# A change to a kernel

A Trainium2 kernel in raw Bass. Each change is traced through the code before it is run; then its result is given, and at the end why.

## The inputs

From the reference program:

~~~python
kernel_name = 'mk_cond_resid_d1_seqx_r2_4b7b71'
_drawn_inputs = setup_inputs
def setup_inputs(seed: int=0):
    np.random.seed(seed)
    _w = jnp.asarray
    def _rec_inputs():
        import jax
        import jax.numpy as jnp
        _rk = jax.random.key(seed)
        x = -0.000125 + 0.9999 * jax.random.normal(jax.random.fold_in(_rk, 1), (16, 512, 512), jnp.float32)
        _lenS = 512 - jax.random.randint(jax.random.fold_in(_rk, 7), (16,), 0, max(1, 512 // 4) + 1, jnp.int32)
        _lenS2 = 512 - jax.random.randint(jax.random.fold_in(_rk, 8), (16,), 0, max(1, 512 // 4) + 1, jnp.int32)
        itok_B_0_7 = jax.random.randint(jax.random.fold_in(_rk, 11), (16,), 0, 8, jnp.int32)
        return (x, itok_B_0_7)
    x, itok_B_0_7 = _rec_inputs()
    def _L0_cond_setup():
        import jax, jax.numpy as jnp
        import numpy as np
        IN, HID, OUT, PART, E = (512, 2048, 512, 128, 8)
        B, N = (16, 1024)
        key = jax.random.key(seed)
        ks = jax.random.split(key, 8)
        s1 = 1.0 / np.sqrt(IN)
        s2 = 1.0 / np.sqrt(HID)
        return {'x': jax.random.normal(ks[0], (B, N, IN), dtype=jnp.float32), 'indices': jax.random.randint(ks[1], (B,), 0, E, dtype=jnp.int64), 'W1': jax.random.uniform(ks[2], (IN, HID), jnp.float32, -s1, s1), 'b1': jax.random.uniform(ks[3], (HID,), jnp.float32, -s1, s1), 'W2': jax.random.uniform(ks[4], (HID, OUT - PART), jnp.float32, -s2, s2), 'b2': jax.random.uniform(ks[5], (OUT - PART,), jnp.float32, -s2, s2), 'We': jax.random.uniform(ks[6], (E, HID, PART), jnp.float32, -s2, s2), 'be': jax.random.uniform(ks[7], (E, PART), jnp.float32, -s2, s2)}
    _L0_cond_all = _L0_cond_setup()
    _L0_cond_in = {k: v for k, v in _L0_cond_all.items() if k in ('W1', 'b1', 'W2', 'b2', 'We', 'be')}
    del _L0_cond_all
    return {'x': x, 'itok_B_0_7': itok_B_0_7, 'L0_cond_W1': _L0_cond_in['W1'], 'L0_cond_b1': _L0_cond_in['b1'], 'L0_cond_W2': _L0_cond_in['W2'], 'L0_cond_b2': _L0_cond_in['b2'], 'L0_cond_We': _L0_cond_in['We'], 'L0_cond_be': _L0_cond_in['be']}
def setup_inputs(seed=0):
    import zlib
    import numpy as np
    out = dict(_drawn_inputs(seed))
    spreads = {}
    factors = {'L0_cond_b1': 6.363, 'L0_cond_b2': 4.872, 'L0_cond_be': 8.0}
    for name, (base, spread) in spreads.items():
        noise = np.random.default_rng([zlib.crc32(name.encode()), seed]).standard_normal(out[name].shape)
        drawn = base * np.exp(spread * noise) if base else spread * noise
        out[name] = jnp.asarray(drawn.astype(out[name].dtype))
    for name, factor in factors.items():
        out[name] = (out[name] * factor).astype(out[name].dtype)
    return out
~~~

## The kernel

This version passes the check below. Parts that the changes do not touch are left out, as marked.

~~~python
from contextlib import ExitStack
import concourse.bass as bass
from concourse import mybir
P = 128
B, N, IN, HID, OUT = 16, 512, 512, 2048, 512
PART, E = 128, 8
SHARED = OUT - PART
NH = N // 2
KC = IN // P
KH = KC // 2
HT = HID // P
OT = OUT // P
ST = SHARED // P
D = 4
C = HT // D
OPS = 7
# ... lines 17 to 23 stand in the diff
BF16 = mybir.dt.bfloat16
ALU = mybir.AluOpType
ACT = mybir.ActivationFunctionType
AX = mybir.AxisListType
P1, P2, P6, P5, P7, P4, P3 = range(OPS)
W_OP = {P1: 0, P2: 1, P4: 2, P6: 3, P3: 4, P5: 5, P7: 6}
A_OP = ((0, 1), (3, 2))
T_OF = {P6: 0, P5: 1, P7: 2, P4: 3}
T_READY = {P5: 1, P6: 2, P7: 3, P4: 4}
BANK_A, BANK_B = range(2)
BANK = {P1: BANK_A, P2: BANK_B, P6: BANK_A, P5: BANK_B, P7: BANK_A, P4: BANK_A, P3: BANK_B}
OPENS = (P1, P2, P5)
W2_BLOCK = {P1: (0, 0), P2: (0, 1), P4: (1, 1)}
W2_SUM = {P6: 0, P3: 1, P5: 2, P7: 3}
H_BLOCK = {P1: (0, 0), P2: (1, 0), P3: (1, 1), P5: (0, 0), P7: (0, 1), P4: (1, 0), P6: (1, 1)}
Q_PLACE = {P1: (0, 0), P2: (0, 1), P6: (1, 0), P5: (1, 1), P7: (2, 0), P4: (2, 1), P3: (3, 0)}
# ... lines 40 to 46 stand in the diff
def build(nc, x, idx, w1, w2, w2p, we, b1, b2, be, out):
    with ExitStack() as ctx:
        def sb(name, shape, dt):
            return ctx.enter_context(nc.sbuf_tensor(name, shape, dt))
        def sem(name):
            return ctx.enter_context(nc.semaphore(name))
        w1_hi = sb("w1_hi", [P, D, OPS, KH, 2, P], F16)
        w1_lo = sb("w1_lo", [P, D, OPS, KH, 2, P], F16)
        w2_hi = sb("w2_hi", [P, D, C, SHARED], F16)
# ... lines 56 to 60 left out
        x_raw = sb("x_raw", [P, 2, KC, N], F32)
# ... lines 62 to 65 left out
        kept = sb("kept", [P, 3, 2, NH], F32)
# ... lines 67 to 69 left out
        b1_sb = sb("b1_sb", [P, HT], F32)
        b2_sb = sb("b2_sb", [P, ST], F32)
        be_sb = sb("be_sb", [P, 2], F32)
        ones = sb("ones", [P, N // 2], BF16)
        gelu_warm = sb("gelu_warm", [P, 1], F32)
        w_max = sb("w_max", [P, 2 * D + 1], BF16)
        first_x_max = sb("first_x_max", [P, KC], BF16)
# ... lines 77 to 86 left out
        w1_scale = sb("w1_scale", [P, D], F32)
# ... lines 88 to 91 left out
        scale = sb("scale", [P, 2, 2], F32)
        inv = sb("inv", [P, 2, 2], F32)
        undo1 = sb("undo1", [P, 2, D], F32)
        undo2 = sb("undo2", [P, 2, 2], F32)
        banks = ctx.enter_context(nc.psum_tensor("banks", [P, 2, 2, NH], F32))
        out_ps = ctx.enter_context(nc.psum_tensor("out_ps", [P, 2, N], F32))
        q_ps = ctx.enter_context(nc.psum_tensor("q_ps", [P, 4, 2, NH], F32))
        tops = q_ps[:, 3, 1]
        w1_tops, w2_tops, first_x_tops = tops[:, 0:D], tops[:, D:2 * D], tops[:, 2 * D:2 * D + KC]
        x_tops, e_tops = tops[:, 12:14], tops[:, 14:15]
# ... lines 102 to 107 stand in the diff
        e_loaded = sem("e_loaded")
        b1_loaded = sem("b1_loaded")
        b2_loaded = sem("b2_loaded")
        out_stored = [sem(f"out_stored{o}") for o in range(OT)]
        ones_set = sem("ones_set")
        first_x_max_done = sem("first_x_max_done")
        first_x_all_done = sem("first_x_all_done")
        x_max_read = sem("x_max_read")
        x_max_done = sem("x_max_done")
        x_all_done = sem("x_all_done")
        w1_max_done = sem("w1_max_done")
        w1_all_done = sem("w1_all_done")
# ... lines 120 to 123 left out
        first_step = sem("first_step")
# ... lines 125 to 128 left out
        w1_scaled = sem("w1_scaled")
# ... lines 130 to 139 left out
        w1_hi_done = sem("w1_hi_done")
        w1_lo_done = sem("w1_lo_done")
        w2_hi_done = sem("w2_hi_done")
        w2_lo_done = sem("w2_lo_done")
# ... lines 144 to 153 left out
        first_l1_done = sem("first_l1_done")
        first_gelu_done = sem("first_gelu_done")
# ... lines 156 to 171 left out
        def place(r, part):
            return h_ring[:, r, part].rearrange("p a n -> p (a n)").bitcast(F32)
        def w1_raw(d):
            if d == 2:
                return x_raw[:, 1].rearrange("p k n -> p (k n)")
            if d == 3:
                return t_sum[:, :, :, :].rearrange("p a k n -> p (a k n)")
            return place(d, 1)
        s_sum = place(1, 1)
        w2_s_sum = t_sum[:, :, :, :].rearrange("p a k n -> p (a k n)").rearrange("p (g k n) -> p g k n", g=2, k=4)
        def w2_raw(d):
# ... lines 183 to 189 stand in the diff
            if i in T_OF:
                return t_sum[:, T_OF[i]]
            return {P1: x_block(par, 0, 0), P2: x_block(par, 1, 0), P3: x_block(par, 1, 1)}[i]
# ... lines 193 to 198 stand in the diff
            return t[:, d, a:a + n].rearrange("p a k j c -> p (a k j c)")
        def plain(b):
            return isinstance(b, int) and b < PLAIN
        def group_free(engine, b, d):
            if d < D - 1:
                engine.wait_ge(l2_done, (D - 1) * b + d + 1)
            elif plain(b):
# ... lines 206 to 222 left out
        def _(sp):
# ... lines 224 to 226 left out
            def load_w1(d):
                sp.dma_start(w1_raw(d), w1[d]).then_inc(w1_loaded[d], 16)
            def load_w2(d):
                sp.dma_start(w2_raw(d), w2[d]).then_inc(w2_loaded[d], 16)
            def load_expert(b, par, after=None):
                e = sp.value_load(idx[0:1, bass.ds(b, 1)], min_val=0, max_val=E - 1)
                if after is not None:
                    sp.wait_ge(e_lo_done, after)
# ... lines 235 to 238 left out
            def store(b, par, o):
                sp.wait_ge(out_ready[o], b + 1)
                sp.dma_start(out[bass.ds(b, 1), o].rearrange("a p n -> (a p) n"),
                             x_raw[:, par, o]).then_inc(out_stored[o], 16)
            def reload_x(b, par, k):
                sp.wait_ge(out_stored[k], 16 * (b - 1))
                load_x(b, par, k)
            def reload_w1(d):
                if d > 0:
                    sp.wait_ge(s_lo_done, d)
                sp.dma_start(s_sum, w1[d]).then_inc(w1_reloaded, 16)
            def reload_w2(half):
                if half == 0:
                    sp.wait_ge(x_lo_done, 2 * OPS)
                else:
                    sp.wait_ge(w2_s_lo_done, 1)
                sp.dma_start(w2_s_sum, w2p[half]).then_inc(w2_reloaded, 16)
            def turn(b, par):
# ... lines 257 to 261 left out
                store(b, par, 3)
                reload_x(b + 2, par, 2)
                reload_x(b + 2, par, 3)
# ... lines 265 to 283 stand in the diff
            load_expert(1, 1, D)
            reload_w1(1)
# ... lines 286 to 300 left out
            with sp.Fori(0, B // 2 - 3) as pair:
                for par in (1, 0):
# ... lines 303 to 309 stand in the diff
        @block.scalar
        def _(act):
            def first_x_split(k):
                act.wait_ge(x_scaled, 1)
                nc.scalar.activation(first_x[0][:, k], x_raw[:, 0, k], ACT.Copy,
                                     scale=scale[:, 0, 0:1]).then_inc(first_x_hi, 1)
            def x_split(b, par, i):
                if i in T_OF:
                    act.wait_ge(t_added, 4 * (b - 1) + T_READY[i])
                if isinstance(b, int) and b == 1:
                    act.wait_ge(first_l1_done, HT)
                else:
                    act.wait_ge(l1_done, OPS * (strassen(b, 0) - 1) + i + 1)
                act.wait_ge(x_scaled, b + 1)
# ... lines 324 to 331 stand in the diff
                act.wait_ge(first_l1_done, C * d + C)
                nc.scalar.activation(flat(w1_hi, d, 3, 4), s_sum, ACT.Copy,
                                     scale=w1_scale[:, d:d + 1]).then_inc(s_hi_done, 1)
            def h_split(b, par, d):
                if isinstance(b, int) and b == 0:
                    act.wait_ge(first_h_scaled, 1)
                    act.wait_ge(first_gelu_done, C * d + C)
                else:
                    act.wait_ge(gelu_done, strassen(b, d) + 1)
                h_free(act, b, d)
                nc.scalar.activation(h_ring[:, d % 2, 0, 0], u[:, d % 2].rearrange("p c n -> p (c n)"), ACT.Copy,
                                     scale=scale[:, par, 1:2]).then_inc(h_hi_done, 1)
            def ht_split(b, par, d):
# ... lines 345 to 347 left out
                nc.scalar.activation(h_ring[:, d % 2, 1, 0], u[:, d % 2].rearrange("p c n -> p (c n)"), ACT.Copy,
                                     scale=scale[:, par, 1:2]).then_inc(ht_hi_done, 1)
# ... lines 350 to 354 left out
            def q_keep(b, par):
# ... lines 356 to 360 left out
                nc.scalar.activation(u_mix[:, :], q_ps[:, 0, 0], ACT.Copy, scale=undo2[:, par, 0:1]).then_inc(q_kept, 1)
            def w2_split(d):
                act.wait_ge(w2_scaled, 1)
                nc.scalar.activation(w2_hi[:, d].rearrange("p c n -> p (c n)"), w2_raw(d), ACT.Copy,
                                     scale=w2_scale[:, :]).then_inc(w2_hi_done, 1)
            def e_split(b, d):
                act.wait_ge(e_scaled, b + 1)
                if not (isinstance(b, int) and b == 0):
                    if d < D - 1 or plain(b - 1):
                        group_free(act, b - 1, d)
                    else:
                        act.wait_ge(o_summed, 2 * (b - 1 - PLAIN) + 2)
                nc.scalar.activation(e_hi[:, d].rearrange("p c n -> p (c n)"), e_raw[:, d], ACT.Copy,
                                     scale=e_scale[:, :]).then_inc(e_hi_done, 1)
            def residual(b, par):
                if isinstance(b, int) and b == 0:
                    act.wait_ge(first_x_lo, KC)
                    act.wait_ge(b2_loaded, 16)
                else:
                    act.wait_ge(x_lo_done, OPS * b)
                act.wait_ge(e_loaded, 32 * (b + 1))
                for o in range(OT):
                    bias = b2_sb[:, o:o + 1] if o < ST else be_sb[:, par:par + 1]
                    done = nc.scalar.activation(x_raw[:, par, o], x_raw[:, par, o], ACT.Identity, bias=bias)
                done.then_inc(residual_done, 1)
            def keep(b, d, k):
                s = strassen(b, d)
# ... lines 388 to 394 stand in the diff
            def first_gelu(d, c):
                n = C * d + c
                act.wait_ge(first_l1_done, n + 1)
# ... lines 398 to 404 stand in the diff
                act.wait_ge(c22_added, s + 1)
                for j in range(2):
                    t = to[:, 2 + j, NH:]
                    nc.scalar.activation(t, t, ACT.Gelu, scale=un, bias=b1_sb[:, C * d + 2 + j:C * d + 3 + j])
                act.wait_ge(l1_done, OPS * s + P4 + 1)
                u_free(act, b, d)
                for j in range(2):
                    done = nc.scalar.activation(to[:, 2 + j, :NH], banks[:, BANK_A, j], ACT.Gelu, scale=un,
                                                bias=b1_sb[:, C * d + 2 + j:C * d + 3 + j])
                done.then_inc(c21_read, 1)
            def last_gelus(b, par, d):
# ... lines 416 to 418 left out
                for j in range(2):
                    done = nc.scalar.activation(to[:, j], to[:, j], ACT.Gelu, scale=un,
                                                bias=b1_sb[:, C * d + j:C * d + j + 1])
                done.then_inc(gelu_done, 1)
            def batch(b, par, last=False, sums=False, w2_s=False):
# ... lines 424 to 476 left out
                if not last:
                    x_split(b + 1, 1 - par, P5)
                    x_split(b + 1, 1 - par, P7)
                last_gelus(b, par, 3)
                if isinstance(b, int) and b == 1:
                    x_split(b + 1, 1 - par, P4)
                    x_split(b + 1, 1 - par, P3)
            act.wait_ge(ones_set, 1)
# ... lines 485 to 522 stand in the diff
                batch(2 * pair + 3, 1)
                batch(2 * pair + 4, 0)
            batch(B - 1, 1, last=True)
            h_split(B - 1, 1, 3)
            ht_split(B - 1, 1, 3)
            q_keep(B - 1, 1)
        @block.vector
        def _(dve):
            def top(to, of):
                return nc.vector.tensor_reduce(to, of, AX.X, ALU.max, apply_absolute_value=True)
            def power(of, e, to_inv, to_scale, high, step, base):
                nc.vector.tensor_scalar(e, of.bitcast(I32), EXP_MASK, None, ALU.bitwise_and).then_inc(step, 1)
                dve.wait_ge(step, base + 1)
                nc.vector.tensor_scalar(to_inv.bitcast(I32), e, EXP_MIN, -float(high << 23), ALU.max, ALU.add
                                        ).then_inc(step, 1)
                dve.wait_ge(step, base + 2)
                return nc.vector.tensor_scalar(to_scale.bitcast(I32), to_inv.bitcast(I32), -1.0, float(254 << 23),
                                               ALU.mult, ALU.add)
            def split_lo(to, of, s, hi):
                return nc.vector.scalar_tensor_tensor(to, of, s, hi, ALU.mult, ALU.subtract)
            def first_x_top(k):
                dve.wait_ge(first_x_loaded[k], 16)
                top(first_x_max[:, k:k + 1], x_raw[:, 0, k]).then_inc(first_x_max_done, 1)
# ... lines 546 to 548 left out
            def x_top(b, par, loads):
                dve.wait_ge(x_loaded[par], 64 * loads)
                top(x_max[:, 0:1], x_raw[:, par].rearrange("p k n -> p (k n)")).then_inc(x_max_read, 1)
                dve.wait_ge(x_max_read, b)
                h_top(b)
            def e_top(b):
                dve.wait_ge(e_loaded, 32 * (b + 1))
# ... lines 556 to 561 stand in the diff
                top(w_max[:, D + d:D + d + 1], w2_raw(d)).then_inc(w2_max_done, 1)
            def x_scales(b, par):
                base = 2 * b - 2
                dve.wait_ge(x_all_done, b + 1)
                nc.vector.tensor_scalar(exps[:, :], x_tops.bitcast(I32), EXP_MASK, None, ALU.bitwise_and
                                        ).then_inc(x_step, 1)
                dve.wait_ge(x_step, base + 1)
                nc.vector.tensor_scalar(inv[:, par].bitcast(I32), exps[:, :], EXP_MIN, -float(TOP_SUMS << 23),
                                        ALU.max, ALU.add).then_inc(x_step, 1)
                dve.wait_ge(x_step, base + 2)
                nc.vector.tensor_scalar(scale[:, par].bitcast(I32), inv[:, par].bitcast(I32), -1.0, float(254 << 23),
                                        ALU.mult, ALU.add)
                nc.vector.tensor_scalar(undo1[:, par], w1_inv[:, :], inv[:, par, 0:1], None, ALU.mult
                                        ).then_inc(x_scaled, 1)
# ... lines 576 to 580 left out
            def first_x_scale():
                dve.wait_ge(first_x_all_done, 1)
                nc.vector.tensor_reduce(first_top[:, :], first_x_tops, AX.X, ALU.max).then_inc(first_step, 1)
# ... lines 584 to 597 stand in the diff
                nc.vector.tensor_scalar(h_slope[:, :], w1_top_all[:, :], float(KC), None, ALU.mult)
                dve.wait_ge(b1_loaded, 16)
                top(h_base[:, :], b1_sb[:, :])
                dve.wait_ge(first_x_max_done, KC)
                nc.vector.tensor_reduce(x_max[:, 0:1], first_x_max[:, :], AX.X, ALU.max).then_inc(first_step, 1)
# ... lines 603 to 609 stand in the diff
            def w2_scales():
                base = 2 * D + 7
                dve.wait_ge(w2_all_done, 1)
                nc.vector.tensor_reduce(w2_top_all[:, :], w2_tops, AX.X, ALU.max).then_inc(first_step, 1)
                dve.wait_ge(first_step, base + 1)
                power(w2_top_all[:, :], w_exps[:, :], out_inv[:, 0:1], w2_scale[:, :], TOP_SUMS, first_step, base + 1
                      ).then_inc(w2_scaled, 1)
            def first_x_split(k):
                dve.wait_ge(first_x_hi, k + 1)
                split_lo(first_x[1][:, k], x_raw[:, 0, k], scale[:, 0, 0:1], first_x[0][:, k]).then_inc(first_x_lo, 1)
            def add_t(b, par):
# ... lines 621 to 627 stand in the diff
                    dve.wait_ge(x_lo_done, OPS * (b - 1))
                nc.vector.tensor_tensor(t_sum[:, 1], b12, b11, ALU.subtract).then_inc(t_added, 1)
                dve.wait_ge(t_added, base + 1)
                nc.vector.tensor_tensor(t_sum[:, 0], b22, t_sum[:, 1], ALU.subtract).then_inc(t_added, 1)
                nc.vector.tensor_tensor(t_sum[:, 2], b22, b12, ALU.subtract).then_inc(t_added, 1)
                dve.wait_ge(t_added, base + 2)
                nc.vector.tensor_tensor(t_sum[:, 3], b21, t_sum[:, 0], ALU.subtract).then_inc(t_added, 1)
            def x_split(b, par, i):
# ... lines 636 to 648 stand in the diff
                dve.wait_ge(s_added, base + 2)
                nc.vector.tensor_tensor(a11, a22, a11, ALU.subtract).then_inc(s_added, 1)
                dve.wait_ge(s_added, base + 3)
                nc.vector.tensor_tensor(a12, a12, a11, ALU.subtract).then_inc(s_added, 1)
            def s_split(d):
                dve.wait_ge(s_hi_done, d + 1)
                split_lo(flat(w1_lo, d, 3, 4), s_sum, w1_scale[:, d:d + 1], flat(w1_hi, d, 3, 4)
                         ).then_inc(s_lo_done, 1)
            def w2_split(d):
                dve.wait_ge(w2_hi_done, d + 1)
                split_lo(w2_lo[:, d].rearrange("p c n -> p (c n)"), w2_raw(d), w2_scale[:, :],
                         w2_hi[:, d].rearrange("p c n -> p (c n)")).then_inc(w2_lo_done, 1)
            def e_split(b, d):
                dve.wait_ge(e_hi_done, D * b + d + 1)
                split_lo(e_lo[:, d].rearrange("p c n -> p (c n)"), e_raw[:, d], e_scale[:, :],
                         e_hi[:, d].rearrange("p c n -> p (c n)")).then_inc(e_lo_done, 1)
            def h_split(b, d, par):
                dve.wait_ge(h_hi_done, D * b + d + 1)
                split_lo(h_ring[:, d % 2, 0, 1], u[:, d % 2].rearrange("p c n -> p (c n)"), scale[:, par, 1:2],
                         h_ring[:, d % 2, 0, 0]).then_inc(h_lo_done, 1)
            def add_ht(b, d):
# ... lines 670 to 672 left out
                base = 4 * (D * (b - PLAIN) + d)
                dve.wait_ge(h_lo_done, D * b + d + 1)
                nc.vector.tensor_tensor(b11, b12, b11, ALU.subtract).then_inc(ht_added, 1)
                dve.wait_ge(ht_added, base + 1)
                nc.vector.tensor_tensor(b12, b22, b12, ALU.subtract).then_inc(ht_added, 1)
                dve.wait_ge(ht_added, base + 2)
                nc.vector.tensor_tensor(b22, b22, b11, ALU.subtract).then_inc(ht_added, 1)
                dve.wait_ge(ht_added, base + 3)
# ... lines 681 to 687 left out
            def add_w2_s(half):
                a11, a12, a22, a21 = (w2_s_sum[:, :, k] for k in range(4))
                base = 4 * half
                dve.wait_ge(w2_reloaded, 16 * half + 16)
                nc.vector.tensor_tensor(a22, a21, a22, ALU.add).then_inc(w2_s_added, 1)
                dve.wait_ge(w2_s_added, base + 1)
                nc.vector.tensor_tensor(a21, a11, a21, ALU.subtract).then_inc(w2_s_added, 1)
                dve.wait_ge(w2_s_added, base + 2)
                nc.vector.tensor_tensor(a11, a22, a11, ALU.subtract).then_inc(w2_s_added, 1)
                dve.wait_ge(w2_s_added, base + 3)
                nc.vector.tensor_tensor(a12, a12, a11, ALU.subtract).then_inc(w2_s_added, 1)
            def w2_s_split(half):
                dve.wait_ge(w2_s_hi_done, half + 1)
                hi, lo = (w2_sums[:, a, 2 * half:2 * half + 2].rearrange("p d k j c -> p (d k j c)") for a in (0, 1))
                split_lo(lo, w2_s_sum.rearrange("p g k n -> p (g k n)"), w2_scale[:, :], hi).then_inc(w2_s_lo_done, 1)
            def c11(b, d):
                s = strassen(b, d)
                dve.wait_ge(copies_done, 3 * s + 1)
                dve.wait_ge(l1_done, OPS * s + P2 + 1)
# ... lines 707 to 709 left out
            def c22(b, d):
                s = strassen(b, d)
                dve.wait_ge(l1_done, OPS * s + P5 + 1)
# ... lines 713 to 715 left out
            def c12(b, d):
                s = strassen(b, d)
                dve.wait_ge(l1_done, OPS * s + P3 + 1)
# ... lines 719 to 730 left out
            def mix(b, par, bank):
# ... lines 732 to 740 left out
                dve.wait_ge(q_summed, 4 * k + bank + 1)
                if bank == 0:
                    dve.wait_ge(residual_done, b + 1)
                    dve.wait_ge(q_kept, k + 1)
                    take(c11, P2, c11).then_inc(q_taken, 1)
                    dve.wait_ge(q_taken, 4 * k + 1)
                    nc.vector.tensor_tensor(c11, c11, u_mix[:, :], ALU.add).then_inc(q_mixed, 1)
                elif bank == 1:
                    dve.wait_ge(q_mixed, 5 * k + 1)
                    take(u_mix[:, :], P6, u_mix[:, :]).then_inc(q_mixed, 1)
                    dve.wait_ge(q_mixed, 5 * k + 2)
                    dve.wait_ge(out_ready[0], b)
                    take(w_mix[:, :], P5, u_mix[:, :]).then_inc(q_taken, 1)
                elif bank == 2:
                    dve.wait_ge(q_taken, 4 * k + 2)
                    take(c22, P7, c22).then_inc(q_mixed, 1)
                    take(u_mix[:, :], P7, u_mix[:, :]).then_inc(q_mixed, 1)
                    take(c21, P4, c21).then_inc(q_taken, 1)
# ... lines 759 to 762 left out
                else:
                    take(c12, P3, c12).then_inc(q_taken, 1)
                    dve.wait_ge(q_taken, 4 * k + 4)
                    nc.vector.tensor_tensor(c12, c12, w_mix[:, :], ALU.add).then_inc(out_ready[0], 1)
            def batch(b, par, loads=None, sums=False, w2_s=False):
# ... lines 768 to 833 left out
                if loads is not None:
                    x_split(b + 1, 1 - par, P1)
                    x_split(b + 1, 1 - par, P2)
                c12(b, 3)
                if loads is not None:
                    for i in (P6, P5, P7):
                        x_split(b + 1, 1 - par, i)
                if isinstance(b, int) and b == 1:
                    x_split(b + 1, 1 - par, P4)
                    x_split(b + 1, 1 - par, P3)
            nc.vector.memset(ones[:, :], 1.0).then_inc(ones_set, 1)
# ... lines 845 to 893 stand in the diff
                batch(2 * pair + 3, 1, pair + 2)
                batch(2 * pair + 4, 0, pair + 3)
            batch(B - 1, 1)
# ... lines 897 to 905 stand in the diff
        def _(pe):
            def product(ps, hi, lo, v_hi, v_lo, start, stop):
# ... lines 908 to 923 stand in the diff
                                   w1_lo[:, d, op, kc, j], first_x[0][:, k], first_x[1][:, k], k == 0, k == KC - 1)
                last.then_inc(first_l1_done, 1)
            def layer1(b, d, i):
                s = strassen(b, d)
                begun = not (isinstance(b, int) and s == 0)
# ... lines 929 to 934 stand in the diff
                    pe.wait_ge(x_lo_done, OPS * (b - 1) + i + 1)
                if i == P1 and begun:
                    pe.wait_ge(c21_read, s)
                if i == P2 and begun:
                    pe.wait_ge(c12_added, s)
                if i == P5:
                    pe.wait_ge(c11_added, s + 1)
                if i == P6:
# ... lines 943 to 949 left out
                for j in range(2):
                    for k in range(KH):
                        last = product(banks[:, BANK[i], j], w1_hi[:, d, W_OP[i], k, j], w1_lo[:, d, W_OP[i], k, j],
                                       x_hi[:, i, k], x_lo[:, i, k], i in OPENS and j == 0 and k == 0,
                                       j == 1 and k == KH - 1)
                last.then_inc(l1_done, 1)
            def plain_unit(b, d, o, c):
                first, last = d == 0 and c == 0, d == D - 1 and c == C - 1
                if o == ST and c == 0:
# ... lines 959 to 964 stand in the diff
                    hi, lo = e_hi[:, d, c], e_lo[:, d, c]
                v = slice(c * N, (c + 1) * N)
                ps = q_ps[:, o].rearrange("p j n -> p (j n)") if o < 2 else out_ps[:, o - 2]
                done = product(ps, hi, lo, h_ring[:, d % 2, 0, 0, v], h_ring[:, d % 2, 0, 1, v], first, last)
                if last:
                    done.then_inc(plain_summed if plain(b) else o_summed, 1)
                return done
            def product_unit(b, d, i):
                bank, n = Q_PLACE[i]
                if d == 0 and n == 0:
                    if not (isinstance(b, int) and b == PLAIN):
                        pe.wait_ge(q_taken, 4 * (b - 1 - PLAIN) + bank + 1)
                    elif bank < 2:
                        pe.wait_ge(out_ready[bank], b)
# ... lines 979 to 982 left out
                for j in range(2):
# ... lines 984 to 988 left out
                    at = (2 * k + j) * N + t * NH
                    done = product(q_ps[:, bank, n], hi, lo, h_ring[:, d % 2, part, 0, at:at + NH],
                                   h_ring[:, d % 2, part, 1, at:at + NH], d == 0 and j == 0 and i in Q_OPENS,
                                   d == D - 1 and j == 1)
# ... lines 993 to 1003 stand in the diff
                    end = sum(Q_UNITS) - 1
                    if unit == 0:
                        pe.wait_ge(h_lo_done, D * b + d + 1)
                    if unit == 2:
                        pe.wait_ge(ht_lo_done, D * (b - PLAIN) + d + 1)
                        if isinstance(b, int) and b == PLAIN:
                            pe.wait_ge(w2_s_lo_done, d // 2 + 1)
                    if unit < 6:
                        done = product_unit(b, d, (P1, P2, P6, P5, P7, P4)[unit])
                    elif unit < end:
                        done = plain_unit(b, d, 2 + (unit - 6) // C, (unit - 6) % C)
                    else:
                        if d == 0:
                            pe.wait_ge(e_scaled, b + 1)
                        elif isinstance(b, int) and b == B - 1:
                            pass
                        elif d == 1:
                            pe.wait_ge(x_scaled, b + 2)
                        elif d == D - 1:
                            pe.wait_ge(e_scaled, b + 2)
                        done = product_unit(b, d, P3)
                if unit == end and d < D - 1:
                    done.then_inc(l2_done, 1)
            def total(to, of, start=True):
                return nc.tensor.matmul(to, ones[:, :P], of, start=start, stop=True, skip_group_check=True)
            def w1_total(a, n):
                pe.wait_ge(w1_max_done, a + n)
                total(w1_tops[:, a:a + n], w_max[:, a:a + n]).then_inc(w1_all_done, n)
            def x_total(b):
                pe.wait_ge(x_max_done, b + 1)
                total(x_tops, x_max[:, :], isinstance(b, int) and b <= PLAIN).then_inc(x_all_done, 1)
            def e_total(b):
                pe.wait_ge(e_max_done, b + 1)
                total(e_tops, e_max[:, :], isinstance(b, int) and b <= PLAIN).then_inc(e_all_done, 1)
            def step(b, d, last=False):
                b2, d2 = (b, d - LAG) if d >= LAG else (b - 1, d - LAG + D)
                unit = 0
                for i in range(OPS):
                    layer1(b, d, i)
                    if d == D - 1 and i == P6 and not last:
                        x_total(b + 1)
                    for _ in range((UNITS if plain(b2) else Q_UNITS)[i]):
                        layer2(b2, d2, unit)
                        unit += 1
# ... lines 1048 to 1086 stand in the diff
            with pe.Fori(3, B - 1) as b:
                for d in range(D):
# ... lines 1089 to 1097 stand in the diff
    from concourse.bass_utils import run_bass_kernel_spmd
    w1 = np.asarray(L0_cond_W1).reshape(2, KH, P, 2, D, 2, P)
    w1 = w1.transpose(4, 2, 3, 0, 1, 5, 6)
    w1 = w1[:, :, (0, 0, 1, 1), (0, 1, 1, 0)]
# ... lines 1102 to 1129 left out
~~~

## The check

Each version is built for the chip and then run in the instruction-level simulator with its race detector on. The run must end, and the outputs must be finite and agree with the reference within bounds. A version can fail by a data race, a semaphore race, a deadlock, NaN or inf, wrong values, a read of memory that it has not written, or a refusal by the build. The simulator fills memory that was never written with NaN and refuses most reads of bytes that still belong to an earlier tile.

## Change 1, to the kernel above

~~~diff
--- before.py
+++ after.py
@@ -17,7 +17,7 @@
 BLOCK = KH * 2 * P
 LAG = 2
 PLAIN = 2
-WARM, WARM_MORE, WARM_LAST = 46, 44, 34
+WARM = 44
 F32 = mybir.dt.float32
 F16 = mybir.dt.float16
 I32 = mybir.dt.int32
@@ -40,7 +40,7 @@
 Q_OPENS = (P1, P6, P7, P3)
 UNITS = (2, 2, 2, 2, 3, 3, 2)
 Q_UNITS = (2, 2, 2, 2, 3, 2, 2)
-RING = 3
+RING = 4
 EXP_MASK = 0x7F800000
 EXP_MIN = float(27 << 23)
 TOP_SUMS, TOP = 12, 14
@@ -102,6 +102,7 @@
         x_loaded = [sem("x_loaded_even"), sem("x_loaded_odd")]
         first_x_loaded = [sem(f"first_x_loaded{k}") for k in range(KC)]
         w1_loaded = [sem(f"w1_loaded{d}") for d in range(D)]
+        w1_rest_loaded = sem("w1_rest_loaded")
         w1_reloaded = sem("w1_reloaded")
         w2_reloaded = sem("w2_reloaded")
         w2_loaded = [sem(f"w2_loaded{d}") for d in range(D)]
@@ -183,7 +184,7 @@
             if d < 2:
                 raw = w2_sums[:, :, :, :, :, :].rearrange("p a d k j c -> p (a d k j c)").bitcast(F32)
                 return raw[:, d * C * SHARED:(d + 1) * C * SHARED]
-            return place(0, 1)[:, :C * SHARED] if d == 2 else kept[:, :, :, :].rearrange("p k j n -> p (k j n)")
+            return place(0, 1)[:, :C * SHARED] if d == 3 else kept[:, :, :, :].rearrange("p k j n -> p (k j n)")
         def x_block(par, kh, nh):
             return x_raw[:, par, KH * kh:KH * (kh + 1), NH * nh:NH * (nh + 1)]
         def x_operand(par, i):
@@ -193,6 +194,8 @@
         first_x = [t[:, :, :, :].rearrange("p i k n -> p (i k n)")[:, :KC * N].rearrange("p (k n) -> p k n", k=KC)
                    for t in (x_hi, x_lo)]
         def first_bank(n):
+            if n % RING == 3:
+                return out_ps[:, 0]
             bank = banks[:, n % RING] if n % RING < 2 else q_ps[:, 2]
             return bank.rearrange("p j n -> p (j n)")
         def flat(t, d, a, n):
@@ -265,19 +268,22 @@
                 load_expert(b + 2, par, D * b + 2 * D)
             for k in range(KC):
                 sp.dma_start(x_raw[:, 0, k], x[0, :, k]).then_inc(first_x_loaded[k], 16)
-            load_w1(0)
+            blocks, raw = w1[0].rearrange("p (a n) -> p a n", a=4), w1_raw(0).rearrange("p (a n) -> p a n", a=4)
+            sp.dma_start(raw[:, 0::3], blocks[:, 0::3]).then_inc(w1_loaded[0], 16)
+            sp.dma_start(raw[:, 1:3], blocks[:, 1:3]).then_inc(w1_rest_loaded, 16)
             load_w1(1)
             sp.dma_start(b1_sb[:, :], b1).then_inc(b1_loaded, 16)
             load_w1(2)
             load_w1(3)
             load_w2(0)
             load_w2(1)
+            load_w2(2)
+            sp.wait_ge(w1_max_done, 1)
+            sp.wait_ge(first_l1_done, C)
             load_w2(3)
-            sp.wait_ge(w1_lo_done, 2)
-            load_w2(2)
             load_expert(0, 0)
             sp.dma_start(b2_sb[:, :], b2).then_inc(b2_loaded, 16)
-            sp.wait_ge(w1_lo_done, 4)
+            sp.wait_ge(w1_lo_done, 3)
             for k in range(KC):
                 load_x(1, 1, k)
             reload_w1(0)
@@ -303,7 +309,7 @@
                     turn(2 * pair + 4 - par, par)
             turn(B - 3, 1)
             for b in (B - 2, B - 1):
-                for o in (1, 2, 3, 0):
+                for o in (2, 1, 3, 0):
                     store(b, b % 2, o)
             for o in range(OT):
                 sp.wait_ge(out_stored[o], 16 * B)
@@ -324,8 +330,11 @@
                 nc.scalar.activation(x_hi[:, i], x_operand(par, i), ACT.Copy,
                                      scale=scale[:, par, 0:1]).then_inc(x_hi_done, 1)
             def w1_split(d, a=0, n=4):
-                act.wait_ge(w1_scaled, d + 1)
-                nc.scalar.activation(flat(w1_hi, d, a, n), w1_raw(d)[:, a * BLOCK:(a + n) * BLOCK], ACT.Copy,
+                act.wait_ge(w1_scaled, d if d > 0 else D)
+                if d == 0:
+                    act.wait_ge(w1_reloaded, 16)
+                raw = w1_raw(d) if d > 0 else s_sum
+                nc.scalar.activation(flat(w1_hi, d, a, n), raw[:, a * BLOCK:(a + n) * BLOCK], ACT.Copy,
                                      scale=w1_scale[:, d:d + 1]).then_inc(w1_hi_done, 1)
             def s_split(d):
                 act.wait_ge(s_added, 4 * d + 4)
@@ -388,7 +397,7 @@
                 first = isinstance(b, int) and s == 0
                 act.wait_ge(l1_done, OPS * s + 2 * k + 1)
                 if first:
-                    act.wait_ge(w2_lo_done, D)
+                    act.wait_ge(w2_lo_done, 3)
                 else:
                     act.wait_ge((c11_added, c12_added, c22_added)[k], s)
                 nc.scalar.activation(kept[:, k], banks[:, BANK_A], ACT.Copy).then_inc(copies_done, 1)
@@ -398,7 +407,7 @@
                 if d >= 2:
                     act.wait_ge(h_lo_done, d - 1)
                 nc.scalar.activation(u[:, d % 2, c], first_bank(n), ACT.Gelu,
-                                     scale=undo1[:, 0, d:d + 1], bias=b1_sb[:, n:n + 1]).then_inc(first_gelu_done, 1)
+                                     scale=undo1[:, 0, d:d + 1] if d > 0 else 1.0, bias=b1_sb[:, n:n + 1]).then_inc(first_gelu_done, 1)
             def gelus(b, par, d):
                 s = strassen(b, d)
                 un, to = undo1[:, par, d:d + 1], u[:, d % 2]
@@ -485,38 +494,41 @@
             nc.scalar.activation(gelu_warm[:, :], ones[:, 0:1], ACT.Gelu)
             for k in range(KC):
                 first_x_split(k)
-            w1_split(0, 0, 2)
-            w1_split(0, 2, 2)
+            w1_split(1, 0, 2)
+            w1_split(1, 2, 2)
             act.wait_ge(b1_loaded, 16)
-            first_gelu(0, 0)
-            first_gelu(0, 1)
-            w1_split(1)
-            first_gelu(0, 2)
-            first_gelu(0, 3)
+            for c in range(C):
+                first_gelu(0, c)
+            first_gelu(1, 0)
+            first_gelu(1, 1)
             w1_split(2)
             h_split(0, 0, 0)
-            for c in range(C):
-                first_gelu(1, c)
+            first_gelu(1, 2)
+            first_gelu(1, 3)
             w1_split(3)
             h_split(0, 0, 1)
-            first_gelu(2, 0)
-            first_gelu(2, 1)
+            for c in range(C):
+                first_gelu(2, c)
+            first_gelu(3, 0)
             w2_split(0)
+            first_gelu(3, 1)
+            first_gelu(3, 2)
             e_split(0, 0)
-            first_gelu(2, 2)
-            first_gelu(2, 3)
             w2_split(1)
             e_split(0, 1)
-            for d in (2, 3):
-                w2_split(d)
-                e_split(0, d)
+            first_gelu(3, 3)
+            w1_split(0, 0, 3)
+            w2_split(2)
+            e_split(0, 2)
             residual(0, 0)
             h_split(0, 0, 2)
+            x_split(1, 1, P1)
+            x_split(1, 1, P2)
             s_split(0)
-            for c in range(C):
-                first_gelu(3, c)
-            for i in range(OPS):
+            for i in (P6, P5, P7, P4, P3):
                 x_split(1, 1, i)
+            w2_split(3)
+            e_split(0, 3)
             batch(1, 1, sums=True)
             batch(2, 0, w2_s=True)
             with act.Fori(0, B // 2 - 2) as pair:
@@ -556,6 +568,8 @@
                 top(e_max[:, :], e_raw[:, :, :].rearrange("p d n -> p (d n)")).then_inc(e_max_done, 1)
             def w1_top(d):
                 dve.wait_ge(w1_loaded[d], 16)
+                if d == 0:
+                    dve.wait_ge(w1_rest_loaded, 16)
                 top(w_max[:, d:d + 1], w1_raw(d)).then_inc(w1_max_done, 1)
             def w2_top(d):
                 dve.wait_ge(w2_loaded[d], 16)
@@ -584,14 +598,14 @@
                 dve.wait_ge(first_step, 1)
                 power(first_top[:, :], exps[:, 0:1], inv[:, 0, 0:1], scale[:, 0, 0:1], TOP_SUMS, first_step, 1
                       ).then_inc(x_scaled, 1)
-            def w1_scales(d):
-                dve.wait_ge(w1_all_done, d + 1 if d < 2 else D)
+            def w1_scales(d, base):
+                dve.wait_ge(w1_all_done, 2 if d == 1 else D)
                 power(w1_tops[:, d:d + 1], w_exps[:, :], w1_inv[:, d:d + 1], w1_scale[:, d:d + 1], TOP_SUMS,
-                      first_step, 2 * d + (3 if d < 2 else 5))
+                      first_step, base)
                 nc.vector.tensor_scalar(undo1[:, 0, d:d + 1], w1_inv[:, d:d + 1], inv[:, 0, 0:1], None, ALU.mult
                                         ).then_inc(w1_scaled, 1)
             def first_h_top():
-                base = 7
+                base = 5
                 dve.wait_ge(w1_max_done, D)
                 nc.vector.tensor_reduce(w1_top_all[:, :], w_max[:, :D], AX.X, ALU.max).then_inc(first_step, 1)
                 dve.wait_ge(first_step, base + 1)
@@ -603,7 +617,7 @@
                 dve.wait_ge(first_step, base + 2)
                 h_top(0)
             def first_h_scale():
-                base = 2 * D + 5
+                base = 2 * D + 3
                 dve.wait_ge(x_all_done, 1)
                 power(x_tops[:, 1:2], exps[:, 1:2], inv[:, 0, 1:2], scale[:, 0, 1:2], TOP_SUMS, first_step, base
                       ).then_inc(first_h_scaled, 1)
@@ -621,7 +635,7 @@
                 b11, b12, b21, b22 = (x_block(par, k, n) for k in (0, 1) for n in (0, 1))
                 base = 4 * (b - 1)
                 if isinstance(b, int) and b == 1:
-                    dve.wait_ge(w1_lo_done, D + 1)
+                    dve.wait_ge(w1_lo_done, D)
                 elif isinstance(b, int) and b == PLAIN + 1:
                     dve.wait_ge(w2_s_lo_done, 2)
                 else:
@@ -636,13 +650,16 @@
                 dve.wait_ge(x_hi_done, OPS * (b - 1) + i + 1)
                 split_lo(x_lo[:, i], x_operand(par, i), scale[:, par, 0:1], x_hi[:, i]).then_inc(x_lo_done, 1)
             def w1_split(d, a=0, n=4):
-                dve.wait_ge(w1_hi_done, d + 2 if d > 0 else a // 2 + 1)
-                split_lo(flat(w1_lo, d, a, n), w1_raw(d)[:, a * BLOCK:(a + n) * BLOCK], w1_scale[:, d:d + 1],
+                dve.wait_ge(w1_hi_done, a // 2 + 1 if d == 1 else d + 1 if d > 0 else D + 1)
+                raw = w1_raw(d) if d > 0 else s_sum
+                split_lo(flat(w1_lo, d, a, n), raw[:, a * BLOCK:(a + n) * BLOCK], w1_scale[:, d:d + 1],
                          flat(w1_hi, d, a, n)).then_inc(w1_lo_done, 1)
             def add_s(d):
                 a11, a12, a22, a21 = (s_sum[:, k * BLOCK:(k + 1) * BLOCK] for k in range(4))
                 base = 4 * d
                 dve.wait_ge(w1_reloaded, 16 * d + 16)
+                if d == 0:
+                    dve.wait_ge(w1_lo_done, D + 1)
                 nc.vector.tensor_tensor(a22, a21, a22, ALU.add).then_inc(s_added, 1)
                 dve.wait_ge(s_added, base + 1)
                 nc.vector.tensor_tensor(a21, a11, a21, ALU.subtract).then_inc(s_added, 1)
@@ -845,49 +862,51 @@
             for k in range(KC):
                 first_x_top(k)
             first_x_scale()
+            w1_top(0)
             first_x_split(0)
             first_x_split(1)
-            w1_top(0)
+            w1_top(1)
             first_x_split(2)
             first_x_split(3)
-            w1_scales(0)
-            w1_split(0, 0, 2)
-            w1_split(0, 2, 2)
-            w1_top(1)
+            w1_scales(1, 3)
+            w1_split(1, 0, 2)
+            w1_split(1, 2, 2)
             w1_top(2)
-            w1_scales(1)
             w1_top(3)
             first_h_top()
-            w1_split(1)
-            w1_scales(2)
-            w1_scales(3)
+            w2_top(0)
+            w1_scales(2, 7)
+            w1_scales(3, 9)
             first_h_scale()
-            w2_top(0)
+            w1_scales(0, 13)
             w1_split(2)
-            w2_top(1)
             h_split(0, 0, 0)
-            w2_top(3)
-            w2_top(2)
+            w1_split(3)
+            for d in (1, 2, 3):
+                w2_top(d)
+            h_split(0, 1, 0)
+            w2_scales()
             e_top(0)
-            w1_split(3)
-            w2_scales()
+            w2_split(0)
             e_scales(0, 0)
-            h_split(0, 1, 0)
-            w2_split(0)
             e_split(0, 0)
             w2_split(1)
             e_split(0, 1)
             x_top(1, 1, 1)
             add_t(1, 1)
-            for d in (2, 3):
-                w2_split(d)
-                e_split(0, d)
+            w1_split(0, 0, 3)
+            w2_split(2)
+            e_split(0, 2)
             h_split(0, 2, 0)
+            x_scales(1, 1)
+            x_split(1, 1, P1)
+            x_split(1, 1, P2)
             add_s(0)
-            x_scales(1, 1)
             s_split(0)
-            for i in range(OPS):
+            for i in (P6, P5, P7, P4, P3):
                 x_split(1, 1, i)
+            w2_split(3)
+            e_split(0, 3)
             batch(1, 1, 1, sums=True)
             batch(2, 0, 2, w2_s=True)
             with dve.Fori(0, B // 2 - 2) as pair:
@@ -897,9 +916,10 @@
             h_split(B - 1, 3, 1)
             add_ht(B - 1, 3)
             ht_split(B - 1, 3, 1)
-            for bank in range(3):
-                mix(B - 1, 1, bank)
+            mix(B - 1, 1, 0)
             finish(B - 1, 1, 2)
+            mix(B - 1, 1, 1)
+            mix(B - 1, 1, 2)
             finish(B - 1, 1, 3)
             mix(B - 1, 1, 3)
         @block.tensor
@@ -908,16 +928,33 @@
                 nc.tensor.matmul(ps, hi, v_hi, start=start, stop=False, skip_group_check=True)
                 nc.tensor.matmul(ps, hi, v_lo, start=False, stop=False, skip_group_check=True)
                 return nc.tensor.matmul(ps, lo, v_hi, start=False, stop=stop, skip_group_check=True)
+            def first_group():
+                raw = w1_raw(0).rearrange("p (a k j c) -> p a k j c", a=4, k=KH, j=2)
+                for k in range(KC):
+                    pe.wait_ge(first_x_loaded[k], 16)
+                    if k == 0:
+                        pe.wait_ge(w1_loaded[0], 16)
+                    if k == KH:
+                        pe.wait_ge(w1_rest_loaded, 16)
+                    for c in range(C):
+                        last = nc.tensor.matmul(first_bank(c), raw[:, A_OP[c // 2][k // KH], k % KH, c % 2],
+                                                x_raw[:, 0, k], start=k == 0, stop=k == KC - 1)
+                        if k == KC - 1:
+                            last.then_inc(first_l1_done, 1)
+                        if k == 0 and c == 0:
+                            pe.wait_ge(first_x_max_done, KC)
+                            total(first_x_tops, first_x_max[:, :]).then_inc(first_x_all_done, 1)
+                        if k == KH and c == 0:
+                            w1_total(0, 2)
             def first_layer1(d, c):
                 n, i, j = C * d + c, c // 2, c % 2
-                if d == 0 and j == 0:
+                if d == 1 and j == 0:
                     pe.wait_ge(w1_lo_done, i + 1)
                 elif c == 0:
-                    pe.wait_ge(w1_lo_done, d + 2)
-                if n >= RING:
-                    pe.wait_ge(first_gelu_done, n - RING + 1)
+                    pe.wait_ge(w1_lo_done, d + 1)
+                pe.wait_ge(first_gelu_done, n - RING + 1)
                 for k in range(KC):
-                    if n == 0:
+                    if n == C:
                         pe.wait_ge(first_x_lo, k + 1)
                     op, kc = A_OP[i][k // KH], k % KH
                     last = product(first_bank(n), w1_hi[:, d, op, kc, j],
@@ -929,6 +966,7 @@
                 if isinstance(b, int) and b == 1:
                     if s == 0 and i == P1:
                         pe.wait_ge(first_gelu_done, HT)
+                        pe.wait_ge(w1_lo_done, D + 1)
                     if i == P6:
                         pe.wait_ge(s_lo_done, d + 1)
                 if d == 0:
@@ -959,6 +997,8 @@
                     pe.wait_ge(e_lo_done, D * b + d + 1)
                 if first and not (isinstance(b, int) and b == 0):
                     pe.wait_ge(out_ready[o], b)
+                elif first and o == 2:
+                    pe.wait_ge(first_gelu_done, HT)
                 if o < ST:
                     hi, lo = (w[:, d, c, o * P:(o + 1) * P] for w in (w2_hi, w2_lo))
                 else:
@@ -993,11 +1033,11 @@
                 if d == D - 1 and (n == 1 or i == P3):
                     done.then_inc(q_summed, 1)
                 return done
-            def layer2(b, d, unit, first=False):
+            def layer2(b, d, unit):
                 if plain(b):
                     if unit == 0:
                         pe.wait_ge(h_lo_done, D * b + d + 1)
-                        if first:
+                        if b == 0:
                             pe.wait_ge(w2_lo_done, d + 1)
                     done, end = plain_unit(b, d, unit // C, unit % C), OT * C - 1
                 else:
@@ -1048,39 +1088,30 @@
                 if d == 0:
                     e_total(b)
             def first_batch():
-                for c in range(C):
-                    first_layer1(0, c)
-                    if c == 1:
-                        w1_total(1, 1)
-                x_total(0)
-                w1_total(2, 2)
+                first_group()
                 for c in range(C):
                     first_layer1(1, c)
+                    if c == 1:
+                        x_total(0)
+                        w1_total(2, 2)
                 for c in range(C):
                     first_layer1(2, c)
-                    if c == 1:
-                        e_total(0)
+                for c in range(C):
+                    first_layer1(3, c)
+                    if c == 0:
                         pe.wait_ge(w2_max_done, D)
                         total(w2_tops, w_max[:, D:2 * D]).then_inc(w2_all_done, 1)
+                    if c == 2:
+                        e_total(0)
                 for unit in range(OT * C):
-                    layer2(0, 0, unit, True)
+                    layer2(0, 0, unit)
                 x_total(1)
-                for c in range(C):
-                    first_layer1(3, c)
                 for unit in range(OT * C):
-                    layer2(0, 1, unit, True)
+                    layer2(0, 1, unit)
             pe.wait_ge(ones_set, 1)
             for _ in range(WARM):
                 nc.tensor.matmul(out_ps[:, 1, :N // 2], ones[:, :P], ones[:, :], start=True, stop=True)
-            pe.wait_ge(first_x_max_done, KC)
-            total(first_x_tops, first_x_max[:, :]).then_inc(first_x_all_done, 1)
-            for _ in range(WARM_MORE):
-                nc.tensor.matmul(out_ps[:, 1, :N // 2], ones[:, :P], ones[:, :], start=True, stop=True)
-            w1_total(0, 1)
-            for _ in range(WARM_LAST):
-                nc.tensor.matmul(out_ps[:, 1, :N // 2], ones[:, :P], ones[:, :], start=True, stop=True)
             first_batch()
-            pe.wait_ge(w2_lo_done, D)
             for b in (1, 2):
                 for d in range(D):
                     step(b, d)
@@ -1089,9 +1120,10 @@
                     step(b, d)
             for d in range(D):
                 step(B - 1, d, True)
-            for d in (D - 2, D - 1):
-                for unit in range(sum(Q_UNITS)):
-                    layer2(B - 1, d, unit)
+            for unit in range(sum(Q_UNITS)):
+                layer2(B - 1, D - 2, unit)
+            for unit in (0, 1, 6, 7, 8, 9, 2, 3, 4, 5, 10, 11, 12, 13, 14):
+                layer2(B - 1, D - 1, unit)
 def kernel(x, itok_B_0_7, L0_cond_W1, L0_cond_b1, L0_cond_W2, L0_cond_b2, L0_cond_We, L0_cond_be):
     import numpy as np
     import concourse.bacc as bacc
~~~

### Trace

1. The diff, in order.
- WARM constants merge.
- RING goes 3 to 4, and `first_bank` gains `out_ps[:, 0]`.
- New semaphore `w1_rest_loaded`.
- `w2_raw(2)` and `w2_raw(3)` swap between `place(0, 1)` and `kept`.
- SP: W1 block 0 loads in two DMAs; new waits before `load_w2(3)`; `w1_lo_done` 3 before `load_x(1)`; final stores go in order 2, 1, 3, 0.
- ACT: `w1_split` order is 1, 2, 3, 0, with 0 taken from `s_sum`; `keep` waits `w2_lo_done` 3; gelu of d = 0 uses scale 1.0; startup is reordered.
- DVE: explicit `first_step` bases, changed wait values, startup and tail reordered.
- PE: `first_group` on raw fp32, `first_layer1` waits, `layer2` waits, new totals order, tail unit order.

2. W1 block 0 load. `raw[:, 0::3]` writes a = 0 and 3, `raw[:, 1:3]` writes a = 1 and 2. The halves are disjoint and cover all 2048 floats of `place(0, 1)`. `first_group` picks `A_OP[c // 2][k // KH]`: for k = 0, 1 that is a = 0 or 3, behind `w1_loaded[0]`; for k = 2, 3 it is 1 or 2, behind `w1_rest_loaded`. The host order (0,0),(0,1),(1,1),(1,0) gives the same meaning. `w1_top(0)` waits on both semaphores. Every read has its bytes.

3. Are the raw matmuls legal? Both operands are fp32 in SBUF, with 128 columns and a moving size of 512. The Trainium skill's TensorE page allows 128 x 512 for every dtype. Outputs are four distinct banks: banks 0 and 1, `q_ps[:, 2]`, `out_ps[:, 0]`. The totals issued between them go to `q_ps[:, 3]`. The PSUM page says a start clears bits only in its own 2 KiB bank, so no open sum loses its bits. Weights and x are unscaled, so gelu scale 1.0 is the right value.

4. Ring of 4. n = 4 waits gelu 1, n = 7 waits 4, n = 15 waits 12. Before batch 0 writes `out_ps[:, 0]`, PE waits `first_gelu_done` 16 (`elif first and o == 2`). Outputs o = 0, 1 use `q_ps` banks 0 and 1, outside the ring. o = 3 uses the warm bank, touched until then only by PE. `layer1(1, 0, P1)` waits gelu 16 for banks 0 and 1.

5. Does `load_w2(3)` overwrite live W1? It targets `place(0, 1)`, read by PE and `w1_top(0)`. SP waits `w1_max_done` 1, and DVE tops block 0 first; `first_l1_done` 4 comes only after the fourth bank's last matmul. Both readers are covered. `load_w2(2)` fills `kept` (1536 floats, equal to C * SHARED) with no earlier user, and `keep` waits `w2_lo_done` 3, reached after split 2. The first later writer of `place(0, 1)` is `ht_split` in batch 2, behind DVE additions that follow `w2_split(3)`.

6. Split counts. ACT increments `w1_hi_done` to 1, 2 (d = 1), 3 (d = 2), 4 (d = 3), 5 (d = 0). DVE waits 1, 2, 3, 4, D + 1 = 5. `w1_scaled` becomes 1, 2, 3, 4 for d = 1, 2, 3, 0, and ACT waits 1, 2, 3, 4. PE waits `w1_lo_done` 1 and 2 for d = 1, then 3, 4. `layer1` at s = 0 waits 5. All agree.

7. The reload. SP waits `w1_lo_done` 3, so blocks 1 and 2 are split; then x of batch 1 may land in `x_raw[:, 1]` and block 0 in `s_sum`. ACT waits `w1_reloaded` 16 and splits a = 0..2, which serve P1, P2, P4. Op 3 is replaced by `s_split(0)` and read at P6 after `s_lo_done`. Could `add_s(0)` change `s_sum` too soon? It waits `w1_lo_done` 5, which follows both halves of the split. `add_t` waits 4, when block 3 has left `t_sum`.

8. `first_step`. x scale ends at 3; `w1_scales(1, 3)` at 5; `first_h_top` base 5 ends at 7; bases 7 and 9 end at 11; `first_h_scale` base 11 ends at 13; `w1_scales(0, 13)` at 15; `w2_scales` base is 2 * 4 + 7 = 15. The chain has no gap.

9. Tops bank conflicts. Each write to `q_ps[:, 3]` needs the previous DVE read finished. `w1_total(0, 2)` needs `w1_max_done` 2, after `first_x_scale`. `x_total(0)` needs `x_max_done` 1, after `w1_scales(1)`. The w2 total needs `w2_max_done` 4, after `w1_scales(0)` and `first_h_scale`. `e_total(0)` needs `e_top(0)`, after the `w2_scales` read. `x_total(1)` follows `x_top(1)`, after `e_scales`. `w1_total(2, 2)` follows `x_total(0)`, while DVE cannot read until 4 or `x_all_done`; that first read of `w1_tops` by `w1_scales(2)` itself waits 4.

10. Startup cycle hunt. ACT `w1_split(2)` needs `w1_total(2, 2)`, issued after n = 5, which needs only gelu 2, earlier on ACT. ACT gelu(2, 0) needs `h_lo_done` 1, which DVE does before its `w1_split(3)`. Gelu(3, 0) needs `h_lo_done` 2, which needs `w2_top(3)`, whose load needs only `first_group`. PE after n = 12 waits `w2_max_done` 4, and DVE reaches that before needing anything later from PE. ACT issues gelu(3, 1) and (3, 2) before `e_split(0, 0)`; n = 14 needs gelu 11 and increments before `e_total`. `h_split(0, 0, 2)` waits on layer 2 of d = 0, which needs w2 and e splits 1, already issued. Its x scales come from `x_total(1)`. No cycle appears.

11. In-place residual. PE now reads `x_raw[:, 0]` directly, and `residual(0, 0)` overwrites it. Is there a wait? ACT gelu(0, 3) waited `first_l1_done` 4, earlier on the same engine, so PE's reads are complete.

12. Removed `pe.wait_ge(w2_lo_done, D)`. `layer2(0, 2)` and `layer2(0, 3)` wait 3 and 4 under `b == 0`; plain b is an int. `e_split(0, 3)` sets `e_lo_done` 4, which SP needs for expert 1; nothing ahead of it needs that load.

13. `x_split(1, 1, P1)` waits `first_l1_done` 16 before reusing `x_hi`, and counts run P1, P2, P6, P5, P7, P4, P3 as numbered 0..6.

14. Tail. Units 0, 1, 6..9, 2..5, 10..14 are all fifteen once. Plain units read `h_ring` part 0, ready at unit 0; unit 2 waits for ht. `q_summed` still goes bank 0, 1, 2, 3. DVE finishes o = 2 between mixes 0 and 1, when its sum is complete and PE is in other banks. The body of `finish` is left out; its printed calls match in o order. Stores 2, 1, 3, 0 wait per-o semaphores, which cannot block DVE.

15. Weighing: no fault was found. The riskiest new access is `load_w2(3)` over raw W1, closed by `sp.wait_ge(first_l1_done, C)` with `w1_max_done` 1. Left risk lies in unprinted bodies and the builder's view of interleaved fp32 groups. The forecast is that the version passes.

Verdict before the run: it passes the check (chance of passing: 84 in 100).

### Result

The version passed the check. It also gave the right result on a Trainium2 chip.

## Why change 1 passed

A near version failed with a data race:

~~~text
PsumBankConflict: PSUM bank conflict (core 0): DVE READ(q_ps) and the earlier PE WRITE(q_ps) both use PSUM bank 7, partitions 0-31, and nothing orders them: the earlier instruction is PE instruction #88 and engine DVE is only synchronized with PE instructions through #87.
Prior Instruction I-2983 :  PE Matmult wait:S[x_max_done]>=1 out=[dt.float32@q_ps_set+1804:[[2048, 128], [1, 2]]] in=[dt.bfloat16@x_max_set:[[2, 128], [1, 2]], dt.bfloat16@ones_set:[[256, 128], [1, 128]]] start_tensor_calc=True stop_tensor_calc=True tile_size=(128, 128) tile_position=(0, 0)  update:S[x_all_done]++1
[cut]
~~~

From that version to this one:

~~~diff
--- before.py
+++ after.py
@@ -1093,6 +1093,6 @@
                     first_layer1(1, c)
                     if c == 1:
+                        x_total(0)
                         w1_total(2, 2)
-                        x_total(0)
                 for c in range(C):
                     first_layer1(2, c)
~~~

The easiest place to break is PSUM bank 7, `q_ps[:, 3]`, which holds both `w1_tops` and `x_tops`. On DVE, `w1_scales(2, 7)` reads `w1_tops` once `w1_all_done` reaches `D` = 4. `w1_total(0, 2)` gives 2 and `w1_total(2, 2)` gives the other 2. In this version `x_total(0)` is issued just before `w1_total(2, 2)`. The skill's TensorE page states that matmuls complete in program order, so the count of 4 also proves that the write of `x_tops` is over.

The near version issues `x_total(0)` second. A count of 4 then says nothing about it, and `w1_scales(2, 7)` or `w1_scales(3, 9)` can read the bank during the write, since DVE waits on `x_all_done` only later, in `first_h_scale()`. The message fits. The prior write waits `x_max_done`>=1 and lands at offset 1804, which is 1792 + 12, the start of `x_tops`. DVE was synchronized only through #87, and the write is #88. The message as printed does not name the DVE read; it is likely the first one in `w1_scales(2, 7)`.

The columns differ, but the skill's PSUM page decides by bank and quadrant: a TensorE write and a VectorE read there at once collide. The chip passed this version; the near version on a chip is not run.

The trace in hindsight. The forecast was right. Step 9 decided it: it noted that `w1_total(2, 2)` follows `x_total(0)` and that `w1_scales(2)` "itself waits 4". It did not spell out that PE's completion order carries that wait over `x_total(0)`. One sentence of step 10 is false: `h_split(0, 0, 2)` scales by `scale[:, 0, 1:2]`, which `first_h_scale()` sets after `x_total(0)`; `x_total(1)` feeds `x_scales(1, 1)`, which serves the `x_split(1, 1, ...)` calls. This does not change the verdict, since `x_total(0)` is issued earlier. Recounted: `first_step` ends at 15 before `w2_scales`, the tail lists 15 units, and `w1_lo_done` reaches 5.

Step 10 took `h_split(0, 0, 2)` through `h_free`, and step 14 took the tail through `finish`; both bodies are left out. The simulator pass settles for the simulator that the startup and the tail end there without deadlock; the chip's right result is a separate run. The doubt about interleaved fp32 groups is settled too: the build took them, and the chip's result was right.

To carry over. When several small matmul results share one PSUM bank and quadrant and a reader waits on only one result's semaphore, check that every other PE write to that bank and quadrant is either issued before the matmul that signals, or held back until the read has finished.
